# A change to a kernel

A Trainium2 kernel in raw Bass. Each change is traced through the code before it is run; then its result is given, and at the end why.

## The inputs

The reference program's inputs, by name, type and shape:

~~~text
x: float32 [8, 256, 512]
ctx_2048: float32 [8, 256, 512]
L0_xattn_Wq: float32 [256, 256]
L0_xattn_bq: float32 [256]
L0_xattn_Wk: float32 [256, 256]
L0_xattn_bk: float32 [256]
L0_xattn_Wv: float32 [256, 256]
L0_xattn_bv: float32 [256]
L0_xattn_Wo: float32 [256, 256]
L0_xattn_bo: float32 [256]
L0_ffn_rms_weight: float32 [512]
L0_ffn_router_w: float32 [512, 8]
L0_ffn_w_gate: float32 [8, 512, 256]
L0_ffn_w_up: float32 [8, 512, 256]
L0_ffn_w_down: float32 [8, 256, 512]
L0_ffn_sw_gate: float32 [512, 256]
L0_ffn_sw_up: float32 [512, 256]
L0_ffn_sw_down: float32 [256, 512]
~~~

## The kernel

This version passes the check below. Parts that the changes do not touch are left out, as marked.

~~~python
from contextlib import ExitStack
import concourse.bass as bass
from concourse import mybir
ALU = mybir.AluOpType
ACT = mybir.ActivationFunctionType
BF16 = mybir.dt.bfloat16
F32 = mybir.dt.float32
F32R = mybir.dt.float32r
I32 = mybir.dt.int32
AX_X = mybir.AxisListType.X
P = 128
B, C, T = 8, 256, 512
KCH = 16
SCALE = float(KCH) ** -0.5
HALVES = 2 * B
HH = 8
CT = C // P
# ... lines 18 to 36 left out
E, F, D = 8, 256, T
FT, DT = F // P, D // P
NTILE = B * C // P
TOPK = 2
BLOCKS = NTILE * TOPK + E - 1
GT = 4
GROUPS = NTILE // GT
STORED = 12
YCUT = 2
DY = D // YCUT
def xattn_ffn_kernel(nc, x, ctxt, wqkv_t, wo_t, bias_cols, rms_w, router_t, gate_up, down,
                     sh_gate_up, sh_down, *outs):
    x_t = x.rearrange("b (o p) t -> b p o t", p=P)
    c_t = ctxt.rearrange("b (o p) t -> b p o t", p=P)
    parts_dram = nc.dram_tensor("parts_dram", [NBUF, 2, PARTS, P, T], F32, kind="Internal").ap()
    den_dram = nc.dram_tensor("den_dram", [HH, T], F32, kind="Internal").ap()
    rec_dram = nc.dram_tensor("rec_dram", [HH, T], F32, kind="Internal").ap()
    num_dram = nc.dram_tensor("num_dram", [HH // GH, GH, KCH, T], F32, kind="Internal").ap()
    h_rows = nc.dram_tensor("h_rows", [NTILE * P + P, D], F32, kind="Internal").ap()
    out_t = [out[0:NTILE * P, :].rearrange("(n p) t -> n p t", p=P) for out in outs]
    rows_dram = nc.dram_tensor("rows_dram", [NBUF, PARTS, HH * TT, P], F32, kind="Internal").ap()
    with ExitStack() as outer:
        def sem(name):
# ... lines 60 to 66 stand in the diff
        attn_high = [sb("attn_high0", [P, T], F32R)]
        stats = sb("stats", [P, B * CT, 6])
        mv = sb("mv", [P, B * CT, 2])
        rstd = sb("rstd", [P, B * CT])
        rs_a = sb("rs_a", [P, B * CT])
        rs_b = sb("rs_b", [P, B * CT])
        rs_c = sb("rs_c", [P, B * CT])
        with ExitStack() as same_place:
            pv_raw = sb("pv_raw", [P, 2, HH // GH, T], F32, same_place)
        act_parts = sb("act_parts", [P, 2 * HH // GH * T], F32R)
# ... lines 77 to 99 stand in the diff
            rows_or_down = sb("rows_or_down", [P, NTILE * D], F32, same_place)
        stacks = sb("stacks", [P, NTILE * D], F32R)
        with ExitStack() as same_place:
            early = sb("early", [P, NTILE * D], F32, same_place)
        down_high = sb("down_high", [P, NTILE * D], F32R)
        front_ps = outer.enter_context(nc.psum_tensor("front_ps", [P, 3, T], F32))
        tr_ps = front_ps[:, 0:2, :]
        lg_ps = front_ps[:, 2, 0:NTILE * E].rearrange("p (t e) -> p t e", e=E)
        h_all = rows_or_down[:, :].rearrange("p (t d) -> p t d", d=D)
        ht_all = early[:, :].rearrange("p (g a t) -> p g a t", a=DT, t=GT * P)
        ht_high = stacks[:, :].rearrange("p (g a t) -> p g a t", a=DT, t=GT * P)
        ht_low = down_high[:, :].rearrange("p (g a t) -> p g a t", a=DT, t=GT * P)
        pick_rows = zeros[:, F:F + P].rearrange("p (i m) -> p i m", i=2)
        pick_ready = sem("pick_ready")
        sh_high_ready = sem("sh_high_ready")
        sh_split = sem("sh_split")
        ht_high_ready = sem("ht_high_ready")
# ... lines 117 to 123 left out
        attn_ctx = ExitStack()
        def asb(name, shape, dt=F32):
            return sb(name, shape, dt, attn_ctx)
# ... lines 127 to 139 left out
        with ExitStack() as same_place:
            w_t = sb("w_t", [P, 3, CT, C], F32, same_place)
        w_parts = asb("w_parts", [P, 2 * 3 * CT * C], F32R)
        w_low, w_high = (w_parts[:, 3 * CT * C * i:3 * CT * C * (i + 1)].rearrange("p (i o c) -> p i o c", i=3, c=C) for i in range(2))
        sh_gu_high = w_parts[:, 0:DT * 2 * F].rearrange("p (a f) -> p a f", a=DT)
        sh_gu_low = c_high[:, :, :, :].rearrange("p i o t -> p (i o t)").rearrange("p (a f) -> p a f", a=DT)
# ... lines 146 to 149 left out
        w_o_high = asb("w_o_high", [P, CT, C], F32R)
        w_o_low = asb("w_o_low", [P, CT, C], F32R)
# ... lines 152 to 171 left out
        x_loaded = [sem(f"x_loaded{b}") for b in range(B)]
# ... lines 173 to 235 left out
        def halves_at(pieces, u):
            for i, units in enumerate(pieces):
                if u in units:
                    return i, [j for j, unit in enumerate(units) if unit == u]
# ... lines 240 to 243 left out
        def value_batch(s):
            return s // 2 + 1 if s % 2 == 0 and s // 2 + 1 < B else None
# ... lines 246 to 256 left out
        def values_before(s):
            return 2 * min((s - 1) // 2 + 2, B) if s > 0 else 2
# ... lines 259 to 262 left out
        LAST = CT * (B - 1)
# ... lines 264 to 292 left out
        def rec_in(sp, n):
            sp.wait_ge(rec_written, 16 * (n + 1))
            sp.dma_start(recip[:, :], rec_dram.rearrange("h (o t) -> h o t", o=1).broadcast_to([HH, KCH, T])
                         ).then_inc(rec_loaded, 16)
        def project_out(pe, b, o, kt, bank):
# ... lines 298 to 302 left out
            if kt == 0 and (b > 0 or o > 0) and not (b == B - 1 and o > 0):
                pe.wait_ge(x1_ready, X1_START + 2 * b + o)
            cols = slice(o * P, (o + 1) * P)
            if b < B - 2:
# ... lines 307 to 309 left out
                for j, (w, a) in enumerate(((w_o_high, attn_high[kt][:, :]), (w_o_high, attn_low[:, b % 2, kt, :]),
                                            (w_o_low, attn_high[kt][:, :]))):
                    mm = nc.tensor.matmul(bank, w[:, kt, cols], a, start=(kt == 0 and j == 0),
                                          stop=(kt == CT - 1 and j == PRODUCTS - 1))
            else:
                mm = nc.tensor.matmul(bank, w_o[:, kt, cols], attn[:, b % 2, kt, :],
# ... lines 316 to 322 left out
        def row_stats(dve, lo, hi):
            for b in range(lo // CT, hi // CT):
                dve.wait_ge(x_loaded[b], 16)
                for t in range(CT * b, CT * (b + 1)):
                    last = nc.vector.bn_stats(stats[:, t, :], x_sb[:, t, :])
# ... lines 328 to 360 left out
        def divide(eng, n):
# ... lines 362 to 364 left out
            eng.tensor_tensor(half, half, recip[:, :], ALU.mult).then_inc(attn_ready, 1)
        def residual(dve, b, o, bank):
            dve.wait_ge(y_ready, 2 * b + o + 1)
            t = CT * b + o
            nc.vector.scalar_tensor_tensor(out=x_sb[:, t, :], in0=bank, scalar=bo_all[:, o:o + 1],
                                           in1=x_sb[:, t, :], op0=ALU.add, op1=ALU.add).then_inc(x1_ready, 1)
# ... lines 371 to 373 left out
        def make_h(dve, t):
            nc.vector.scalar_tensor_tensor(out=h_all[:, t, :], in0=x_sb[:, t, :], scalar=mv[:, t, 0:1], in1=rms_bc[:, :],
                                           op0=ALU.subtract, op1=ALU.mult).then_inc(h_part, 1)
            dve.wait_ge(h_part, t + 1)
            nc.vector.tensor_scalar(h_all[:, t, :], h_all[:, t, :], rstd[:, t:t + 1], None, ALU.mult).then_inc(h_ready, 1)
        def ht_of(t):
            return ht_all[:, t // GT, :, t % GT * P:(t % GT + 1) * P]
        def turned_h(t):
            return tr_ps[:, t % 2, :].rearrange("p (a t) -> p a t", a=DT)
        def turn_h(pe, t):
# ... lines 384 to 390 left out
            for a in range(DT):
                mm = nc.tensor.transpose(tr_ps[:, t % 2, a * P:(a + 1) * P], h_all[:, t, a * P:(a + 1) * P], ident[:, :])
            mm.then_inc(h_turned, 1)
        def logits(pe, t):
            pe.wait_ge(ht_ready, t + 1)
            for a in range(DT):
                mm = nc.tensor.matmul(lg_ps[:, t, :], ht_all[:, t // GT, a, t % GT * P:(t % GT + 1) * P], w_rt[:, a, :],
                                      start=(a == 0), stop=(a == DT - 1))
            mm.then_inc(lg_ready, 1)
        def rows_high(act, g, pieces):
            act.wait_ge(h_stored[g], 16 * GT)
            act.wait_ge(h_turned, GT * (g + 1))
            act.wait_ge(ht_ready, GT * (g + 1))
            nc.scalar.activation(ht_high[:, g, pieces, :], ht_all[:, g, pieces, :], ACT.Copy).then_inc(ht_high_ready, 1)
        def rows_low(dve, g, pieces, ready):
            dve.wait_ge(ht_high_ready, ready)
            dve.wait_ge(lg_ready, GT * (g + 1))
            nc.vector.tensor_tensor(ht_low[:, g, pieces, :], ht_all[:, g, pieces, :], ht_high[:, g, pieces, :].bitcast(F32),
                                    ALU.subtract).then_inc(ht_split, 1)
        def store_h(pool, t):
            pool.wait_ge(h_ready, t + 1)
            nc.gpsimd.dma_start(h_rows[t * P:(t + 1) * P, :], h_all[:, t, :]).then_inc(h_stored[t // GT], 16)
# ... lines 413 to 423 left out
        with nc.Block() as block:
            @block.sync
            def _(sp):
                sp.dma_start(x_sb[:, 0:CT, :], x_t[0]).then_inc(x_loaded[0], 16)
# ... lines 428 to 430 left out
                sp.dma_start(w_o[:, :, :], wo_t).then_inc(wo_loaded, 16)
                def load_x(lo, hi):
                    for b in range(lo, hi):
                        sp.dma_start(x_sb[:, CT * b:CT * b + CT, :], x_t[b]).then_inc(x_loaded[b], 16)
# ... lines 435 to 476 left out
                load_x(4, B)
                for s in range(HALVES):
# ... lines 479 to 502 left out
                    if s == HALVES - 3:
                        sp.wait_ge(y_ready, CT * (B - 2))
                        sp.dma_start(rms_bc[:, :], rms_w.rearrange("(o d) -> o d", o=1).broadcast_to([P, D])).then_inc(front_loaded, 16)
                        sp.dma_start(w_rt[:, :, :], router_t).then_inc(front_loaded, 16)
                        sp.wait_ge(qk_ready, 2 * HALVES)
                        sp.wait_ge(v_ready, 2 * B)
                        sp.dma_start(sh_gu[:, :, :], sh_gate_up).then_inc(shared_loaded, 16)
                        sp.dma_start(sh_dn[:, :, :], sh_down).then_inc(shared_loaded, 16)
            @block.gpsimd
            def _(pool):
# ... lines 513 to 526 left out
                def low(n, i):
                    pool.wait_ge(high_ready, 2 * n + i + 1)
                    nc.gpsimd.tensor_tensor(parts[:, i, 1, :], qk32[:, i, :], parts[:, i, 0, :].bitcast(F32),
                                            ALU.subtract).then_inc(low_ready, 1)
                def normalize(b):
# ... lines 532 to 535 left out
                    for ct in range(CT):
                        t = CT * b + ct
                        last = nc.gpsimd.tensor_scalar(xn[:, ct, :], x_sb[:, t, :], mv[:, t, 0:1], rstd[:, t:t + 1],
                                                       ALU.subtract, ALU.mult)
                    last.then_inc(xn_ready, 1)
                def split_xn(b):
                    pool.wait_ge(xn_ready, b + 1)
                    nc.gpsimd.tensor_copy(xn_high[:, :, :], xn).then_inc(xn_high_ready, 1)
                    pool.wait_ge(xn_high_ready, b - 1)
                    nc.gpsimd.tensor_tensor(xn_low, xn, xn_high[:, :, :].bitcast(F32), ALU.subtract).then_inc(xn_split, 1)
                def split_attn(b):
                    pool.wait_ge(attn_ready, ATTN_START + 2 * (b + 1))
                    if b == 0:
                        pool.wait_ge(dump_cleared, 16 * (1 + YCUT))
# ... lines 550 to 552 left out
                    for kt in range(CT):
                        half = attn[:, b % 2, kt, :]
                        nc.gpsimd.tensor_copy(attn_high[kt][:, :], half).then_inc(attn_high_ready, 1)
                        pool.wait_ge(attn_high_ready, CT * b + kt + 1)
                        nc.gpsimd.tensor_tensor(attn_low[:, b % 2, kt, :], half, attn_high[kt][:, :].bitcast(F32),
                                                ALU.subtract).then_inc(attn_split, 1)
                def split_c(b):
                    pool.wait_ge(c_loaded[b % 2], 16 * (b // 2 + 1))
                    nc.gpsimd.tensor_copy(c_high[:, b % 2, :, :], c_sb[:, b % 2, :, :]).then_inc(c_high_ready, 1)
                    pool.wait_ge(c_high_ready, b - 1)
                    nc.gpsimd.tensor_tensor(c_low[:, b % 2, :, :], c_sb[:, b % 2, :, :], c_high[:, b % 2, :, :].bitcast(F32),
                                            ALU.subtract).then_inc(c_split, 1)
                def split_w(i, lo, hi):
                    nc.gpsimd.tensor_copy(w_high[:, lo:hi, :, :], w_t[:, lo:hi, :, :]).then_inc(w_high_ready, 1)
                    pool.wait_ge(w_high_ready, i + 1)
                    nc.gpsimd.tensor_tensor(w_low[:, lo:hi, :, :], w_t[:, lo:hi, :, :], w_high[:, lo:hi, :, :].bitcast(F32),
                                            ALU.subtract).then_inc(w_split, 1)
# ... lines 570 to 576 left out
                for s in range(HALVES):
                    if out_batch(s) is not None and out_batch(s) < B - 2:
                        split_attn(out_batch(s))
                    b = (s + 4) // 2
                    if s % 2 == 0 and b < B:
# ... lines 582 to 587 left out
                    if s % 2 == 0 and b < B:
# ... lines 589 to 596 left out
                    if s == 1:
                        pool.wait_ge(wo_loaded, 16)
                        nc.gpsimd.tensor_copy(w_o_high[:, :, :], w_o[:, :, :]).then_inc(wo_high_ready, 1)
                        pool.wait_ge(wo_high_ready, 1)
                        nc.gpsimd.tensor_tensor(w_o_low[:, :, :], w_o[:, :, :], w_o_high[:, :, :].bitcast(F32),
                                                ALU.subtract).then_inc(wo_split, 1)
                    if s == HALVES - 2:
                        pool.wait_ge(y_ready, CT * (B - 2))
                        nc.gpsimd.memset(zeros[:, :], 0.0).then_inc(zeros_ready, 1)
                    if s == HALVES - 2:
                        pool.wait_ge(shared_loaded, 16 * 2)
                        for a in range(DT):
                            nc.gpsimd.tensor_copy(sh_gu_high[:, a, :], sh_gu[:, a, :]).then_inc(sh_high_ready, 1)
                            pool.wait_ge(sh_high_ready, a + 1)
                            nc.gpsimd.tensor_tensor(sh_gu_low[:, a, :], sh_gu[:, a, :], sh_gu_high[:, a, :].bitcast(F32),
                                                    ALU.subtract).then_inc(sh_split, 1)
                    if s == HALVES - 1:
                        for t in range(2 * GT):
# ... lines 615 to 617 left out
                    if s == HALVES - 1:
                        for t in range(2 * GT, STORED):
                            store_h(pool, t)
                    if s == 1:
                        pool.wait_ge(zeros_ready, 1)
                        nc.gpsimd.dma_start(h_rows[NTILE * P:, :], zeros[:, :]).then_inc(dump_cleared, 16)
                        for i in range(YCUT):
                            nc.gpsimd.dma_start(outs[i][NTILE * P:, :], zeros[:, 0:DY]).then_inc(dump_cleared, 16)
                pool.wait_ge(dump_cleared, 16 * (1 + YCUT))
            @block.scalar
            def _(act):
# ... lines 629 to 634 left out
                def v_copy(b, r):
# ... lines 636 to 639 left out
                    for half in range(2):
                        last = nc.scalar.activation(v_t[(2 * b + half) % NBUF][:, 2 * r:2 * r + 2, :, 0:KCH],
                                                    pieces[:, :, half, :, :], ACT.Copy)
# ... lines 643 to 662 left out
                def pv_copy(g0):
# ... lines 664 to 667 left out
                    nc.scalar.activation(pv_raw[:, g0 // 2 % 2, g0 % 2, :], pv_ps[:, :], ACT.Copy).then_inc(pv_copied, 1)
# ... lines 669 to 692 left out
            def _(pe):
# ... lines 694 to 699 left out
                def project_qk(n, i, kts=range(CT)):
# ... lines 701 to 722 left out
                    else:
                        if i == 0:
                            pe.wait_ge(w_split, 1)
                            pe.wait_ge(c_split, b - 1)
                            high, low = c_high[:, b % 2, :, :], c_low[:, b % 2, :, :]
                        else:
                            pe.wait_ge(xn_split, b - 1)
                            high, low = xn_high, xn_low
                        for kt in kts:
                            for j, (w, src) in enumerate(((w_high, high), (w_high, low), (w_low, high))):
# ... lines 733 to 736 left out
                def project_v(b, r, tiles=(0, 1)):
# ... lines 738 to 744 left out
                    for i in tiles:
# ... lines 746 to 748 left out
                        here, there = slice(st * P, (st + 1) * P), proj_ps[:, C * i:C * (i + 1)]
                        for kt in range(CT):
# ... lines 751 to 753 left out
                            else:
                                for j, (src, w) in enumerate(((c_high, w_high), (c_high, w_low), (c_low, w_high))):
# ... lines 756 to 822 left out
                for o in range(CT):
                    for kt in range(CT):
                        mm = nc.tensor.matmul(st_ps[:, 0, o:o + 1], w_o[:, kt, o * P:(o + 1) * P], bv_col[:, kt:kt + 1],
# ... lines 826 to 887 left out
            def _(dve):
                def normalize(b):
                    if b > 0:
                        dve.wait_ge(qk_ready, 4 * b)
                    for ct in range(CT):
                        t = CT * b + ct
                        last = nc.vector.tensor_scalar(xn[:, ct, :], x_sb[:, t, :], mv[:, t, 0:1], rstd[:, t:t + 1],
                                                       ALU.subtract, ALU.mult)
# ... lines 896 to 909 left out
                def max_parts(i, units):
# ... lines 911 to 915 left out
                    nc.vector.tensor_tensor(nm_parts[0:units, 1, :], proj_ps[0:units, 0:P], nm_parts[0:units, 0, :].bitcast(F32),
                                            ALU.subtract).then_inc(nm_parts_ready, 1)
                nc.vector.memset(zeros[:, :], 0.0).then_inc(zeros_ready, 1)
                nc.vector.memset(recip[:, :], 0.0).then_inc(attn_ready, ATTN_START)
# ... lines 920 to 943 left out
                def row_stats_of(b, o):
                    t = CT * b + o
                    dve.wait_ge(x1_ready, X1_START + t + 1)
                    nc.vector.bn_stats(stats[:, t, :], x_sb[:, t, :]).then_inc(stats_ready, 1)
                found = UNITS + AHEAD
                for s in range(HALVES):
                    for u in range(0, UNITS, TILES):
# ... lines 951 to 956 left out
                        if s == 3 and u == 20:
                            row_variance(dve, 4 * CT, B * CT)
                        if s == 3 and u == 22:
                            rstd_guess(dve, 4 * CT, B * CT)
                        if s == 3 and u in (24, 26, 28):
                            rstd_step(dve, 4 * CT, B * CT, (u - 24) // 2, scale_ready if u == 28 else None)
# ... lines 963 to 972 left out
                        if s == HALVES - 2 and u == 0:
                            dve.wait_ge(stats_ready, EARLY)
                            dve.wait_ge(xn_ready, B)
# ... lines 976 to 981 left out
                        if e == 0:
# ... lines 983 to 986 left out
                            dve.wait_ge(v_ready, 2 * B)
# ... lines 988 to 995 left out
                        if e == EARLY:
                            dve.wait_ge(st_ready, UNITS * (HALVES - 1) + 1)
                            dve.wait_ge(dump_cleared, 16 * (1 + YCUT))
# ... lines 999 to 1001 left out
                            token_scale(dve, EARLY, LAST)
                        if e is not None and 1 <= e <= EARLY:
                            dve.wait_ge(h_turned, e)
                            nc.vector.tensor_copy(ht_of(e - 1), turned_h(e - 1)).then_inc(ht_ready, 1)
        attn_ctx.close()
        token_ctx = ExitStack()
        def tsb(name, shape, dt=F32):
            return sb(name, shape, dt, token_ctx)
        def tps(name, shape, dt=F32):
            return token_ctx.enter_context(nc.psum_tensor(name, shape, dt))
        w_gu = tsb("w_gu", [P, E, DT, 2 * F])
        w_dn = rows_or_down[:, :].rearrange("p (e a d) -> p e a d", e=E, a=FT)
        w_dn_low = stacks[:, :].rearrange("p (e a d) -> p e a d", e=E, a=FT)
        w_dn_high = down_high[:, :].rearrange("p (e a d) -> p e a d", e=E, a=FT)
        silu_g = attn[:, 0, :, :]
        sh_act = pv_raw
# ... lines 1018 to 1025 stand in the diff
        small = tsb("small", [P, 12, NTILE])
        blk = tsb("blk", [P, 48, E])
        blk_e = tsb("blk_e", [P, 64])
        blk_i = tsb("blk_i", [P, 64], I32)
        SLOTS = TOPK * NTILE
        VALS = 5
        slot_i = tsb("slot_i", [P, 4, SLOTS], I32)
        iota_i = tsb("iota_i", [P, P], I32)
        iota = tsb("iota", [P, 64])
        iota_bf = tsb("iota_bf", [P, P], BF16)
        ids_i = tsb("ids_i", [P, NTILE + 1], I32)
        dump = tsb("dump", [P, 1])
        rank = tsb("rank", [P, E])
        wf = rt[:, 3, :, :].rearrange("p t e -> p (t e)")[:, 0:2 * SLOTS].rearrange("p (i s) -> p i s", i=2)
        place = tsb("place", [P, 2, SLOTS], BF16)
        vals = tsb("vals", [P, SLOTS, VALS], BF16)
        found = rt[:, 0:2, :, :].rearrange("p i t e -> p (i t e)")[:, 0:VALS * BLOCKS].rearrange("p (v k) -> p v k", v=VALS)
        weight = tsb("weight", [P, BLOCKS])
        row_i = tsb("row_i", [P, BLOCKS], I32)
        GROUP = GT * D
        KEPT = 6
        free = rows_or_down[:, 0:2 * GROUP].bitcast(BF16)
        in_block = free[:, 0:SLOTS * VALS * BLOCKS].rearrange("p (n v k) -> p n v k", v=VALS, k=BLOCKS)
        is_block = free[:, SLOTS * VALS * BLOCKS:SLOTS * (VALS + 1) * BLOCKS].rearrange("p (n k) -> p n k", k=BLOCKS)
        in_part = rows_or_down[:, 2 * GROUP:3 * GROUP].bitcast(BF16)[:, 0:SLOTS * P].rearrange("p (n q) -> p n q", q=P)
        chosen = tsb("chosen", [P, NTILE, E], BF16)
        before = tsb("before", [P, P], BF16)
        ones_bf = tsb("ones_bf", [P, P], BF16)
        cnt_all = tps("cnt_all", [P, D])
        cnt_ps = cnt_all[:, 0:2 * NTILE * E].rearrange("p (i t e) -> p i t e", i=2, e=E)
        found_ps = cnt_all[:, 2 * NTILE * E:2 * NTILE * E + VALS * BLOCKS]
        big_ps = tps("big_ps", [P, 4, 2 * F])
        gu_ps = big_ps[:, 0, :]
        last_num, last_den = big_ps[:, 3, :], cnt_all[:, :]
        at_ps = big_ps[:, 1, 0:FT * P].rearrange("p (a t) -> p a t", a=FT)
        y_ps = big_ps[:, 2:4, :]
# ... lines 1062 to 1067 stand in the diff
        actH_ready = sem("actH_ready")
        const_ready = sem("const_ready")
        ids_ready = sem("ids_ready")
        gap_ready = sem("gap_ready")
        egap_ready = sem("egap_ready")
        chosen_ready = sem("chosen_ready")
        cnt_ready = sem("cnt_ready")
        places_ready = sem("places_ready")
        found_ready = sem("found_ready")
        blocks_ready = sem("blocks_ready")
        row_ready = sem("row_ready")
        shgu_ready = sem("shgu_ready")
        shsilu_done = sem("shsilu_done")
        shact_ready = sem("shact_ready")
        shdn_ready = sem("shdn_ready")
# ... lines 1083 to 1088 stand in the diff
        act_ready = sem("act_ready")
        act_turned = sem("act_turned")
        actT_ready = sem("actT_ready")
        dn_ready = sem("dn_ready")
        y_copied = sem("y_copied")
# ... lines 1094 to 1100 stand in the diff
                for e in range(1, E):
                    sp.dma_start(w_gu[:, e, :, :], gate_up[e]).then_inc(wgu_loaded, 16)
                def store_base(t):
                    sp.wait_ge(shared_added, t + 1)
                    for i in range(YCUT):
                        sp.dma_start(out_t[i][t], x_sb[:, t, DY * i:DY * (i + 1)]
                                     ).then_inc(base_first if t < 2 * RING else base_rest, 16)
                for t in range(2 * RING):
                    store_base(t)
                sp.wait_ge(found_ready, 1)
# ... lines 1111 to 1119 stand in the diff
                sp.wait_ge(base_rest, 16 * YCUT * (NTILE - 2 * RING))
            @block.gpsimd
            def _(pool):
                nc.gpsimd.iota(iota_i[:, :], [[1, P]], base=0, channel_multiplier=0).then_inc(const_ready, 1)
                nc.gpsimd.memset(ones_bf[:, :], 1.0).then_inc(const_ready, 1)
                nc.gpsimd.iota(ids_i[:, :], [[P, NTILE + 1]], base=0, channel_multiplier=1).then_inc(ids_ready, 1)
                pool.wait_ge(const_ready, 2)
                nc.gpsimd.affine_select(out=before[:, :], in_=ones_bf[:, :], compare_op=ALU.is_ge, fill=0.0,
                                        base=-1, pattern=[[1, P]], channel_multiplier=-1).then_inc(const_ready, 1)
                for t in range(STORED, NTILE):
                    store_h(pool, t)
                def gather(k):
                    if k >= RING:
                        pool.wait_ge(in_turned, k - RING + 1)
                    nc.gpsimd.indirect_dma_start(
                        h_in[:, k % RING, :], None, h_rows,
                        bass.IndirectOffsetOnAxis(ap=row_i[:, k:k + 1], axis=0)).then_inc(in_loaded[k % RING], 16)
                pool.wait_ge(row_ready, 1)
                for g in range(GROUPS):
                    pool.wait_ge(h_stored[g], 16 * GT)
                pool.wait_ge(base_first, 16 * YCUT * 2 * RING)
                for k in range(RING):
                    gather(k)
                pool.wait_ge(dump_cleared, 16 * (1 + YCUT))
                pool.wait_ge(base_rest, 16 * YCUT * (NTILE - 2 * RING))
                for k in range(BLOCKS):
                    pool.wait_ge(y_copied, k + 1)
                    for i in range(YCUT):
                        if k >= 1:
                            pool.wait_ge(y_added[i], 16 * k)
                        nc.gpsimd.indirect_dma_start(
                            outs[i], bass.IndirectOffsetOnAxis(ap=row_i[:, k:k + 1], axis=0),
                            y_sb[:, k % RING, DY * i:DY * (i + 1)], None, compute_op=ALU.add).then_inc(y_added[i], 16)
                    if k + RING < BLOCKS:
                        gather(k + RING)
                for i in range(YCUT):
                    pool.wait_ge(y_added[i], 16 * BLOCKS)
            @block.scalar
            def _(act):
                def turn_h(t):
                    act.wait_ge(h_turned, t + 1)
                    nc.scalar.activation(ht_of(t), turned_h(t), ACT.Copy).then_inc(ht_ready, 1)
# ... lines 1162 to 1166 left out
                everything = slice(0, DT)
                rows_high(act, 1, everything)
                silu(0)
                rows_high(act, 2, everything)
                silu(1)
                for t in range(EARLY, NTILE):
                    turn_h(t)
                rows_high(act, 3, everything)
                silu(2)
                act.wait_ge(gap_ready, 1)
                nc.scalar.activation(small[:, 3, :], small[:, 2, :], ACT.Exp).then_inc(egap_ready, 1)
                for j in range(3, FT * GROUPS):
                    silu(j)
                for e in range(E):
                    act.wait_ge(wdn_loaded[e], 16)
                    nc.scalar.activation(w_dn_high[:, e, :, :], w_dn[:, e, :, :], ACT.Copy).then_inc(wdn_high, 1)
                def turn_in(k):
# ... lines 1184 to 1191 stand in the diff
                        for i in range(YCUT):
                            act.wait_ge(y_added[i], 16 * (k - RING + 1))
                    nc.scalar.activation(y_sb[:, k % RING, :], y_ps[:, k % 2, :], ACT.Copy,
                                         scale=weight[:, k:k + 1]).then_inc(y_copied, 1)
                turn_in(0)
                act.wait_ge(base_first, 16 * YCUT * 2 * RING)
                act.wait_ge(row_ready, 1)
                for k in range(BLOCKS):
                    act.wait_ge(gu_ready, k + 1)
                    if k >= 1:
                        act.wait_ge(act_ready, k)
                    else:
                        act.wait_ge(shact_ready, FT * GROUPS)
                    nc.scalar.activation(silu_g[:, 0, 0:F], gu_ps[:, 0:F], ACT.Silu).then_inc(silu_done, 1)
                    if k + 1 < BLOCKS:
# ... lines 1207 to 1212 stand in the diff
                def shared_gates(j, which=(0, 1)):
                    g, c = j // FT, j % FT
                    if j == 0:
                        pe.wait_ge(sh_split, DT)
                    pe.wait_ge(ht_split, DT + g)
                    if j >= 2:
                        pe.wait_ge(shact_ready, j - 1)
                    for i in which:
                        cols = slice(i * F + c * P, i * F + (c + 1) * P)
                        for a in range(DT):
                            for p, (w, h) in enumerate(((sh_gu_high, ht_high), (sh_gu_high, ht_low), (sh_gu_low, ht_high))):
                                mm = nc.tensor.matmul(big_ps[:, 2 * (j % 2) + i, :], w[:, a, cols], h[:, g, a, :],
                                                      start=(a == 0 and p == 0), stop=(a == DT - 1 and p == PRODUCTS - 1))
                    if 1 in which:
                        mm.then_inc(shgu_ready, 1)
                def shared_down(t):
                    g = t // GT
                    pe.wait_ge(shact_ready, FT * (g + 1))
# ... lines 1231 to 1234 left out
                    for c in range(FT):
                        mm = nc.tensor.matmul(tr_ps[:, t % 2, :], sh_act[:, g % 2, c, t % GT * P:(t % GT + 1) * P],
                                              sh_dn[:, c, :], start=(c == 0), stop=(c == FT - 1))
                    mm.then_inc(shdn_ready, 1)
                def out_last(o):
                    pe.wait_ge(ht_ready, EARLY - 1 + o)
                    for kt in range(CT):
                        project_out(pe, B - 1, o, kt, tr_ps[:, o, :])
                def last_half():
                    pe.wait_ge(pick_ready, 1)
                    pe.wait_ge(pv_copied, 2 * HALVES)
                    for i, bank in enumerate((last_num, last_den)):
# ... lines 1247 to 1265 left out
                for t in range(GT):
# ... lines 1267 to 1276 left out
                shared_down(GT)
                shared_down(GT + 1)
# ... lines 1279 to 1284 left out
                shared_down(GT + 2)
                shared_down(GT + 3)
                shared_gates(7)
                for t in range(2 * GT, 3 * GT):
                    shared_down(t)
                for t in range(3 * GT, NTILE):
                    shared_down(t)
                def turn_in(k):
                    pe.wait_ge(in_loaded[k % RING], 16 * (k // RING + 1))
                    if k >= 2:
                        pe.wait_ge(inT_ready, k - 1)
                    else:
                        pe.wait_ge(shared_added, NTILE - 1 + k)
                    for a in range(DT):
                        mm = nc.tensor.transpose(tr_ps[:, k % 2, a * P:(a + 1) * P], h_in[:, k % RING, a * P:(a + 1) * P],
                                                 ident[:, :])
                    mm.then_inc(in_turned, 1)
                def down(k, expert):
                    pe.wait_ge(actT_ready, k + 1)
                    if k == 0:
                        pe.wait_ge(wdn_low, E)
                    if k >= 2:
                        pe.wait_ge(y_copied, k - 1)
                    for a in range(FT):
                        for i, (act, w) in enumerate(((act_high, w_dn_high), (act_high, w_dn_low), (act_low, w_dn_high))):
                            mm = nc.tensor.matmul(y_ps[:, k % 2, :], act[:, a, :], w[:, bass.ds(expert, 1), a, :],
                                                  start=(a == 0 and i == 0), stop=(a == FT - 1 and i == PRODUCTS - 1))
                    mm.then_inc(dn_ready, 1)
                def turn_act(k):
                    pe.wait_ge(act_ready, k + 1)
                    if k >= 1:
                        pe.wait_ge(actT_ready, k)
                    for a in range(FT):
                        mm = nc.tensor.transpose(at_ps[:, a, :], act_gu[:, a * P:(a + 1) * P], ident[:, :])
                    mm.then_inc(act_turned, 1)
                expert_reg = [pe.alloc_register(f"expert_reg{i}") for i in range(2)]
                def load_expert(k):
                    pe.reg_load(expert_reg[k % 2], blk_i[0:1, k:k + 1])
                def expert_of(k):
                    return pe.snap(expert_reg[k % 2], min_val=0, max_val=E - 1)
                pe.wait_ge(blocks_ready, 1)
# ... lines 1326 to 1338 stand in the diff
                    if k + 1 < BLOCKS:
                        turn_in(k + 1)
                    if k >= 1:
                        down(k - 1, expert_of(k - 1))
                    if k + 1 < BLOCKS:
                        load_expert(k + 1)
                turn_act(BLOCKS - 1)
                down(BLOCKS - 1, expert_of(BLOCKS - 1))
            @block.vector
            def _(dve):
                V = nc.vector
                def shared_act(j):
                    g, c = j // FT, j % FT
                    dve.wait_ge(shsilu_done, j + 1)
                    if g >= 2:
                        dve.wait_ge(shdn_ready, GT * (g - 1))
                    V.tensor_tensor(sh_act[:, g % 2, c, :], silu_g[:, j % 2, :], big_ps[:, 2 * (j % 2) + 1, :],
                                    ALU.mult).then_inc(shact_ready, 1)
                def shared_add(t):
                    dve.wait_ge(shdn_ready, t + 1)
                    V.tensor_tensor(x_sb[:, t, :], x_sb[:, t, :], tr_ps[:, t % 2, :], ALU.add).then_inc(shared_added, 1)
                everything = slice(0, DT)
                make_h(dve, EARLY)
                dve.wait_ge(last_ready, 1)
                V.reciprocal(recip[:, :], last_den).then_inc(recip_ready, 1)
                dve.wait_ge(recip_ready, 1)
                dve.wait_ge(x1_ready, X1_START + CT * (B - 2))
                V.tensor_tensor(attn[:, 1, 1, :], last_num, recip[:, :], ALU.mult).then_inc(attn_ready, 1)
# ... lines 1367 to 1372 left out
                chained(dve, V.tensor_scalar(rank[:, :], iota[:, 0:E], -1.0, float(E), ALU.mult, ALU.add))
                dve.wait_ge(ids_ready, 1)
                V.tensor_copy(dump[:, :], ids_i[:, NTILE:NTILE + 1])
                rows_low(dve, 1, everything, DT + 1)
                shared_act(0)
                for o in range(CT):
                    residual(dve, B - 1, o, tr_ps[:, o, :])
                    dve.wait_ge(x1_ready, X1_START + LAST + o + 1)
                    chained(dve, V.bn_stats(stats[:, LAST + o, :], x_sb[:, LAST + o, :]))
# ... lines 1382 to 1385 left out
                rows_low(dve, 2, everything, DT + 2)
                def by_expert(ap):
                    return ap.rearrange("p (t o) -> p t o", o=1).broadcast_to([P, NTILE, E])
                def by_tile(ap):
                    return ap.rearrange("p (o e) -> p o e", o=1).broadcast_to([P, NTILE, E])
# ... lines 1391 to 1403 left out
                V.tensor_tensor(small[:, 2, :], small[:, 1, :], small[:, 0, :], ALU.subtract).then_inc(gap_ready, 1)
# ... lines 1405 to 1407 left out
                rows_low(dve, 3, everything, DT + 3)
# ... lines 1409 to 1420 left out
                chained(dve, V.tensor_tensor(blk[:, 0:NTILE, :],
                                             total.rearrange("p (o e) -> p o e", o=1).broadcast_to([P, NTILE, E]),
                                             blk_e[:, 0:NTILE].rearrange("p (t o) -> p t o", o=1).broadcast_to([P, NTILE, E]),
# ... lines 1424 to 1428 left out
                for s in (1, 2, 4):
                    V.tensor_copy(dst[:, 0:s], src[:, 0:s])
                    chained(dve, V.tensor_tensor(dst[:, s:E], src[:, s:E], src[:, 0:E - s], ALU.add))
                    src, dst = dst, (spare if dst is na else na)
                ends, first = src, dst
                chained(dve, V.tensor_tensor(first, ends, nb, ALU.subtract))
                chained(dve, V.tensor_scalar(first, first, float(P), None, ALU.mult))
                chained(dve, V.tensor_tensor(POS, run, TOT, ALU.subtract))
                chained(dve, V.tensor_tensor(POS, POS, by_tile(first), ALU.add))
                chained(dve, V.tensor_tensor(POS, POS, cnt_ps[:, 0, :, :], ALU.add))
                for c, m in enumerate((M1, M2)):
# ... lines 1440 to 1448 left out
                for c in range(TOPK):
                    done = V.tensor_tensor(slot_i[:, 3, c * NTILE:(c + 1) * NTILE], ids_i[:, 0:NTILE],
                                           slot_i[:, 2, c * NTILE:(c + 1) * NTILE], ALU.subtract)
# ... lines 1452 to 1462 left out
                chained(dve, V.tensor_tensor(wf[:, 1, :], wf[:, 0, :], vals[:, :, 2], ALU.subtract))
                chained(dve, V.tensor_copy(vals[:, :, 3], wf[:, 1, :]))
                chained(dve, V.tensor_tensor(vals[:, :, 4], wf[:, 1, :], vals[:, :, 3], ALU.subtract))
                dve.wait_ge(shgu_ready, 2 * FT)
                chained(dve, V.tensor_tensor(is_block, iota_bf[:, 0:BLOCKS].rearrange("p (o k) -> p o k", o=1).broadcast_to([P, SLOTS, BLOCKS]),
                                             by_slot(place[:, 1, :], BLOCKS), ALU.is_equal))
                shared_act(4)
                for v in range(VALS):
                    V.tensor_tensor(in_block[:, :, v, :], is_block, by_slot(vals[:, :, v], BLOCKS), ALU.mult)
                    if v == VALS - 2:
                        shared_act(5)
                dve.wait_ge(shgu_ready, 3 * FT)
# ... lines 1475 to 1478 left out
                chained(dve, V.tensor_tensor(blk[:, 0:BLOCKS, 0:E - 1],
                                             iota[:, 0:BLOCKS].rearrange("p (t o) -> p t o", o=1).broadcast_to([P, BLOCKS, E - 1]),
                                             ends[:, 0:E - 1].rearrange("p (o e) -> p o e", o=1).broadcast_to([P, BLOCKS, E - 1]),
                                             ALU.is_ge))
                chained(dve, V.tensor_reduce(blk_e[:, 0:BLOCKS], blk[:, 0:BLOCKS, 0:E - 1], AX_X, ALU.add))
                V.tensor_copy(blk_i[:, 0:BLOCKS], blk_e[:, 0:BLOCKS]).then_inc(blocks_ready, 1)
# ... lines 1485 to 1489 left out
                chained(dve, V.scalar_tensor_tensor(out=found[:, 0, :], in0=found[:, 0, :], scalar=16.0, in1=found[:, 1, :],
                                                    op0=ALU.mult, op1=ALU.add))
                chained(dve, V.tensor_tensor(found[:, 2, :], found[:, 2, :], found[:, 3, :], ALU.add))
                V.tensor_tensor(weight[:, :], found[:, 2, :], found[:, 4, :], ALU.add)
                V.tensor_scalar(row_i[:, :], found[:, 0, :], dump[:, 0:1], None, ALU.add).then_inc(row_ready, 1)
                shared_act(7)
                def split_down(e):
                    dve.wait_ge(wdn_high, e + 1)
                    V.tensor_tensor(w_dn_low[:, e, :, :], w_dn[:, e, :, :], w_dn_high[:, e, :, :].bitcast(F32),
                                    ALU.subtract).then_inc(wdn_low, 1)
                for e in range(E):
                    shared_add(NTILE - E + e)
                    split_down(e)
                def turn_copy(k):
                    dve.wait_ge(act_turned, k + 1)
                    if k >= 1:
                        dve.wait_ge(dn_ready, k)
# ... lines 1507 to 1519 stand in the diff
    import numpy as np
    import concourse.bacc as bacc
    from concourse.bass_utils import run_bass_kernel_spmd
    def turned(w):
        return np.asarray(w).T.reshape(CT, P, C).transpose(1, 0, 2)
    def by_channel(a):
        cut = a.reshape(*a.shape[:-1], CT, PAIRS, TILES, KCH)
        return np.moveaxis(cut, (-1, -2, -3), (-3, -2, -1)).reshape(a.shape)
    def column(b):
        return np.asarray(b).reshape(CT, P).T
    wk, wq, wv, wo = (turned(inputs[f"L0_xattn_W{n}"]) for n in "kqvo")
    bk, bq, bv, bo = (np.asarray(inputs[f"L0_xattn_b{n}"]) for n in "kqvo")
    laid = {
        "x": inputs["x"], "ctx_2048": inputs["ctx_2048"],
        "wqkv_t": np.stack([by_channel(wk), by_channel(wq), wv], axis=1),
        "wo_t": wo,
        "bias_cols": np.stack([column(by_channel(bk)), column(by_channel(bq)), column(bo), column(bv)], axis=1),
# ... lines 1537 to 1543 left out
    laid["gate_up"] = np.concatenate([by_row(inputs["L0_ffn_w_gate"]), by_row(inputs["L0_ffn_w_up"])], axis=-1)
# ... lines 1545 to 1553 left out
    for i in range(YCUT):
        args.append(nc.dram_tensor(f"out_{i}", (B * C + P, DY), F32, kind="ExternalOutput").ap())
    xattn_ffn_kernel(nc, *args)
    r = run_bass_kernel_spmd(nc, [arrays], core_ids=[0])
    return np.concatenate([r.results[0][f"out_{i}"][:B * C] for i in range(YCUT)], axis=-1).reshape(B, C, T)
~~~

## The check

Each version is built for the chip and then run in the instruction-level simulator with its race detector on. The run must end, and the outputs must be finite and agree with the reference within bounds. A version can fail by a data race, a semaphore race, a deadlock, NaN or inf, wrong values, a read of memory that it has not written, or a refusal by the build. The simulator fills memory that was never written with NaN and refuses most reads of bytes that still belong to an earlier tile. The race detector takes semaphore waits and drains, with what follows from them, as order. Queue order serves between TensorE's matmuls and transposes, except in the row-tile case below; on another engine it does not order a compute instruction's write after an earlier compute instruction's read, whatever the distance. It also counts as data races, when nothing orders them, two engines on one PSUM bank and 32-partition quadrant, reads included; two matmuls from different row tiles of one tiling mode into one bank and quadrant; and two Pool instructions in which different Q7 cores both read or both write the same 16 partitions, the cores being counted from each operand's start partition. A wait on an engine's compute instruction covers its earlier compute instructions. Most reads of SBUF or PSUM bytes last written under another tensor's name are refused, padding included.

## Change 1, to the kernel above

~~~diff
--- before.py
+++ after.py
@@ -60,7 +60,10 @@
             return outer.enter_context(nc.semaphore(name))
         def sb(name, shape, dt=F32, stack=outer):
             return stack.enter_context(nc.sbuf_tensor(name, shape, dt))
-        x_sb = sb("x_sb", [P, B * CT, T])
+        with ExitStack() as same_place:
+            x_sb = sb("x_sb", [P, B * CT, T], F32, same_place)
+        ring = sb("ring", [P, B * CT // 2, T])
+        gate_high = sb("gate_high", [P, E, 2 * F], F32R)
         ident = sb("ident", [P, P])
         with ExitStack() as same_place:
             zeros = sb("zeros", [P, D], F32, same_place)
@@ -77,23 +80,28 @@
         with ExitStack() as same_place:
             attn = sb("attn", [P, 2, CT, T], F32, same_place)
         attn_low = sb("attn_low", [P, 2, CT, T], F32R)
-        recip = sb("recip", [P, T])
+        with ExitStack() as same_place:
+            recip = sb("recip", [P, T], F32, same_place)
+        rows_in_parts = sb("rows_in_parts", [P, 2, 2 * P], F32R)
         den = sb("den", [P, HH * T // P])
         bo_all = sb("bo_all", [P, CT])
         bias = sb("bias", [P, 4, CT])
         bqk, bo_col, bv_col = bias[:, 0:2, :], bias[:, 2, :], bias[:, 3, :]
-        w_o = sb("w_o", [P, CT, C])
         warm = sb("warm", [P, 1])
-        with ExitStack() as same_place:
-            sh_gu = sb("sh_gu", [P, DT, 2 * F], F32, same_place)
-        c_high = sb("c_high", [P, 2, CT, T], F32R)
-        with ExitStack() as same_place:
-            sh_dn = sb("sh_dn", [P, FT, D], F32, same_place)
-        xn_high = sb("xn_high", [P, CT, T], F32R)
-        w_rt = sb("w_rt", [P, DT, E])
-        with ExitStack() as same_place:
-            rms_bc = sb("rms_bc", [P, D], F32, same_place)
-        attn_high += [sb("attn_high1", [P, T], F32R)]
+        with ExitStack() as gate_place:
+            w_o = sb("w_o", [P, CT, C], F32, gate_place)
+            with ExitStack() as same_place:
+                sh_gu = sb("sh_gu", [P, DT, 2 * F], F32, same_place)
+            c_high = sb("c_high", [P, 2, CT, T], F32R, gate_place)
+            with ExitStack() as same_place:
+                sh_dn = sb("sh_dn", [P, FT, D], F32, same_place)
+            xn_high = sb("xn_high", [P, CT, T], F32R, gate_place)
+            w_rt = sb("w_rt", [P, DT, E], F32, gate_place)
+            with ExitStack() as same_place:
+                rms_bc = sb("rms_bc", [P, D], F32, same_place)
+            attn_high += [sb("attn_high1", [P, T], F32R, gate_place)]
+        gate_low = sb("gate_low", [P, E, 2 * F], F32R)
+        gate_rest = sb("gate_rest", [P, DT * E])
         front_loaded = sem("front_loaded")
         shared_loaded = sem("shared_loaded")
         with ExitStack() as same_place:
@@ -1018,8 +1026,9 @@
         act_gu = zeros[:, 0:F]
         act_high, act_low = (act_parts[:, F * i:F * (i + 1)].rearrange("p (a t) -> p a t", a=FT) for i in range(2))
         RING = 4
-        h_in = x_sb[:, 0:RING, :]
-        y_sb = x_sb[:, RING:2 * RING, :]
+        h_in = ring[:, 0:RING, :]
+        y_sb = ring[:, RING:2 * RING, :]
+        in_high, in_low = (rows_in_parts[:, i, :].rearrange("p (r t) -> p r t", t=P) for i in range(2))
         h_t = attn[:, 1, :, :].rearrange("p r (a t) -> p r a t", a=DT)
         NR = 8
         rt = tsb("rt", [P, NR, NTILE, E])
@@ -1062,6 +1071,7 @@
         last_ready = sem("last_ready")
         recip_ready = sem("recip_ready")
         wgu_loaded = sem("wgu_loaded")
+        wgu0_loaded = sem("wgu0_loaded")
         wdn_loaded = [sem(f"wdn_loaded{e}") for e in range(E)]
         wdn_high = sem("wdn_high")
         wdn_low = sem("wdn_low")
@@ -1083,6 +1093,10 @@
         shared_added = sem("shared_added")
         in_loaded = [sem(f"in_loaded{i}") for i in range(RING)]
         in_turned = sem("in_turned")
+        inH_ready = sem("inH_ready")
+        inL_ready = sem("inL_ready")
+        gate_cut = sem("gate_cut")
+        gate_split = sem("gate_split")
         inT_ready = sem("inT_ready")
         gu_ready = sem("gu_ready")
         silu_done = sem("silu_done")
@@ -1094,7 +1108,9 @@
         y_added = [sem(f"y_added{i}") for i in range(YCUT)]
         base_first = sem("base_first")
         base_rest = sem("base_rest")
-        OUT_AFTER = GT - 1
+        PARTS_FROM = 5
+        def cut_in(k):
+            return range(3 * k - 3, min(3 * k, E)) if 1 <= k <= 3 else ()
         with nc.Block() as block:
             @block.sync
             def _(sp):
@@ -1111,9 +1127,9 @@
                 for e in range(KEPT):
                     sp.dma_start(w_dn[:, e, :, :], down[e]).then_inc(wdn_loaded[e], 16)
                 sp.wait_ge(shgu_ready, FT * GROUPS)
+                sp.dma_start(w_gu[:, 0, :, :], gate_up[0]).then_inc(wgu0_loaded, 16)
                 for e in range(KEPT, E):
                     sp.dma_start(w_dn[:, e, :, :], down[e]).then_inc(wdn_loaded[e], 16)
-                sp.dma_start(w_gu[:, 0, :, :], gate_up[0]).then_inc(wgu_loaded, 16)
                 for t in range(2 * RING, NTILE):
                     store_base(t)
                 sp.wait_ge(base_first, 16 * YCUT * 2 * RING)
@@ -1184,8 +1200,11 @@
                     act.wait_ge(in_turned, k + 1)
                     if k >= 2:
                         act.wait_ge(gu_ready, k - 1)
-                    nc.scalar.activation(h_t[:, k % 2, :, :], tr_ps[:, k % 2, :].rearrange("p (a t) -> p a t", a=DT),
-                                         ACT.Copy).then_inc(inT_ready, 1)
+                    turned = tr_ps[:, k % 2, :].rearrange("p (a t) -> p a t", a=DT)
+                    n = 1 if k >= PARTS_FROM else 0
+                    if n > 0:
+                        nc.scalar.activation(in_high[:, k % 2, :], turned[:, 0, :], ACT.Copy).then_inc(inH_ready, 1)
+                    nc.scalar.activation(h_t[:, k % 2, n:DT, :], turned[:, n:DT, :], ACT.Copy).then_inc(inT_ready, 1)
                 def y_copy(k):
                     act.wait_ge(dn_ready, k + 1)
                     if k >= RING:
@@ -1207,6 +1226,10 @@
                         turn_in(k + 1)
                     if k >= 1:
                         y_copy(k - 1)
+                    if k == 1:
+                        act.wait_ge(base_rest, 16 * YCUT * (NTILE - 2 * RING))
+                    for e in cut_in(k):
+                        nc.scalar.activation(gate_high[:, e, :], w_gu[:, e, 0, :], ACT.Copy).then_inc(gate_cut, 1)
                 y_copy(BLOCKS - 1)
             @block.tensor
             def _(pe):
@@ -1326,13 +1349,20 @@
                 pe.wait_ge(shact_ready, FT * GROUPS)
                 load_expert(0)
                 turn_in(0)
-                pe.wait_ge(wgu_loaded, 16 * E)
+                pe.wait_ge(wgu_loaded, 16 * (E - 1))
+                pe.wait_ge(wgu0_loaded, 16)
                 for k in range(BLOCKS):
                     expert = expert_of(k)
+                    if k >= PARTS_FROM:
+                        pe.wait_ge(act_ready, k)
+                        pe.wait_ge(inL_ready, k - PARTS_FROM + 1)
+                        pe.wait_ge(gate_split, E)
+                        for i, (h, w) in enumerate(((in_high, gate_high), (in_high, gate_low), (in_low, gate_high))):
+                            nc.tensor.matmul(gu_ps[:, :], h[:, k % 2, :], w[:, bass.ds(expert, 1), :], start=(i == 0), stop=False)
                     if k >= 1:
                         turn_act(k - 1)
                     pe.wait_ge(inT_ready, k + 1)
-                    for a in range(DT):
+                    for a in range(1 if k >= PARTS_FROM else 0, DT):
                         mm = nc.tensor.matmul(gu_ps[:, :], h_t[:, k % 2, a, :], w_gu[:, bass.ds(expert, 1), a, :],
                                               start=(a == 0), stop=(a == DT - 1))
                     mm.then_inc(gu_ready, 1)
@@ -1507,13 +1537,23 @@
                     V.tensor_copy(act_high, at_ps[:, :, :]).then_inc(actH_ready, 1)
                     dve.wait_ge(actH_ready, k + 1)
                     V.tensor_tensor(act_low, at_ps[:, :, :], act_high.bitcast(F32), ALU.subtract).then_inc(actT_ready, 1)
+                def split_in(k):
+                    dve.wait_ge(inH_ready, k - PARTS_FROM + 1)
+                    V.tensor_tensor(in_low[:, k % 2, :], tr_ps[:, k % 2, 0:P], in_high[:, k % 2, :].bitcast(F32),
+                                    ALU.subtract).then_inc(inL_ready, 1)
                 for k in range(BLOCKS):
                     if k >= 1:
                         turn_copy(k - 1)
+                    for e in cut_in(k - 1):
+                        dve.wait_ge(gate_cut, e + 1)
+                        V.tensor_tensor(gate_low[:, e, :], w_gu[:, e, 0, :], gate_high[:, e, :].bitcast(F32),
+                                        ALU.subtract).then_inc(gate_split, 1)
                     dve.wait_ge(silu_done, k + 1)
                     if k >= 1:
                         dve.wait_ge(act_turned, k)
                     V.tensor_tensor(act_gu[:, :], silu_g[:, 0, 0:F], gu_ps[:, F:2 * F], ALU.mult).then_inc(act_ready, 1)
+                    if PARTS_FROM <= k + 1 < BLOCKS:
+                        split_in(k + 1)
                 turn_copy(BLOCKS - 1)
         token_ctx.close()
 def kernel(**inputs):
~~~

### Trace

1. Hunks in order.
- `x_sb` is freed at once. `ring` [P,8,512] and `gate_high` [P,8,512] F32R take its place.
- `recip` is freed, and `rows_in_parts` [P,2,256] F32R overlays it.
- `w_o`, `c_high`/`sh_gu`, `xn_high`/`sh_dn`, `w_rt` and `rms_bc`/`attn_high1` go into `gate_place`. `gate_low` and `gate_rest` overlay them, and `warm` moves.
- `h_in` and `y_sb` become `ring` views. `in_high` and `in_low` are new.
- New semaphores are `wgu0_loaded`, `inH_ready`, `inL_ready`, `gate_cut` and `gate_split`.
- `OUT_AFTER` goes, while `PARTS_FROM = 5` and `cut_in` come.
- SP loads `w_gu[:, 0]` earlier, on its own semaphore.
- ACT `turn_in` splits its PSUM copy in two from k = 5. The ACT loop adds a `base_rest` wait and the gate copies.
- PE adds three F32R products into `gu_ps` for k >= 5 and starts the plain products at a = 1.
- DVE adds the `gate_low` subtractions and `split_in`, which reads `tr_ps`.

2. Bytes. `x_sb` is 16*512*4 = 32768, and `ring` plus `gate_high` are 16384 + 16384. `recip` is 2048, and `rows_in_parts` is 2*256*4 = 2048. The gate place holds w_o 2048 + c_high 8192 + xn_high 4096 + w_rt 128 + attn_high1 2048 = 16512. `gate_low` 16384 + `gate_rest` 128 is also 16512. There is no growth.

3. Does `ring` overwrite live `x_sb` tiles? It covers tiles 0 to 7. The gathers wait `base_first` >= 16*2*8 = 256, and ACT waits the same before its loop, so the stores of t < 8 have read those tiles. Later reads of `h_in` and `y_sb` use the name `ring`, and their writers (gather, `y_copy`) do too.

4. Does `gate_high` overwrite tiles 8 to 15 too early? ACT at k = 1 runs `act.wait_ge(base_rest, 16 * YCUT * (NTILE - 2 * RING))`, which is 256, before its first gate copy. Those stores followed `shared_added`. This holds.

5. Gate loops. `cut_in(1)` = 0..2, `cut_in(2)` = 3..5, `cut_in(3)` = 6..7, eight in all. DVE takes them at k = 2, 3, 4 with `gate_cut` waits e+1. `gate_split` reaches 8, and PE asks for E = 8 from k = 5. ACT's reads of `w_gu[:, e, 0, :]` come after `gu_ready` >= 2. PE raised that only after `wgu_loaded` 16*7 and `wgu0_loaded` 16, so the loads have landed. The early load of expert 0 still follows `sp.wait_ge(shgu_ready, FT * GROUPS)`, which protects the `sh_gu_high` bytes in `w_parts` should the two overlap.

6. Does `gate_low` overwrite live data? `sh_dn` and `sh_gu_low` were read by PE before `shdn_ready` 16, which DVE waited for in `shared_add(15)`. The `w_o` readers end in `y_ready`, waited in `residual`. `rms_bc` is read by the first instruction of `make_h`, and the `h_part` wait follows it. The `w_rt` readers end in `lg_ready`, waited by `rows_low`. Every one is ordered before DVE's k = 2.

7. `recip` is last read by the DVE product that raises `attn_ready`. The first write of `in_high` is in ACT's `turn_in(5)`, after `act_ready` >= 4, a later DVE instruction. A wait on it covers the earlier read. For `in_low`, DVE waits on `inH_ready`, itself behind that ACT wait.

8. Matmul operands: `h[:, k % 2, :]` is [P,128], the weight slice is [P,1,512], and the output is one bank of 512 fp32. The i = 0 product starts the group, and a = 1..3 have start False, so one group stays open with one clear. The writers of `gate_high`, `gate_low`, `in_high` and `in_low` write F32R tensors. DVE has one PSUM input in `split_in`, which is legal.

9. PE at k = 5: `act_ready` 5 shows that DVE has read `gu_ps` for block 4 and, through `silu_done`, that ACT has too. Waiting for `inL_ready` 1 needs DVE k = 4, `act_ready` 5 and then `split_in(5)`. That needs `inH_ready` 1 from ACT k = 4, `in_turned` 6, and PE's `turn_in(5)` at k = 4, already issued. No cycle. At the last trip `PARTS_FROM <= k + 1 < BLOCKS` stops at block 38, BLOCKS being 16*2+7 = 39, and ACT's `turn_in` stops there too.

10. Bank sharing at block 5. `tr_ps = front_ps[:, 0:2, :]`, so `tr_ps[:, 1, :]` is 512 fp32, exactly one 2 KiB bank, over all four quadrants. ACT runs two reads of it:
`nc.scalar.activation(in_high[:, k % 2, :], turned[:, 0, :], ACT.Copy).then_inc(inH_ready, 1)` and then
`nc.scalar.activation(h_t[:, k % 2, n:DT, :], turned[:, n:DT, :], ACT.Copy).then_inc(inT_ready, 1)`.
DVE runs `dve.wait_ge(inH_ready, k - PARTS_FROM + 1)` and reads `tr_ps[:, k % 2, 0:P]`. Is the second ACT read ordered against the DVE read?

11. DVE's waits before `split_in(5)` are `act_turned` 4, `silu_done` 5 and `inH_ready` 1. ACT's `silu` for block 4 and the `in_high` copy both precede the `h_t` copy, so none covers it. `act_turned` is raised by PE's `turn_act(3)` at k = 4, which precedes `turn_in(5)`. DVE never waits for `inT_ready`. In the other direction, ACT waits between its two copies for nothing. Its next `act_ready` wait comes after the `h_t` copy.

12. The columns are disjoint (0 to 127 against 128 to 511), but the bank and quadrants are the same. The Trainium skill's PSUM page states that a ScalarE read with a VectorE read on one bank and quadrant collides, disjoint columns included. `inH_ready` releases DVE just as ACT issues the longer second read, so overlap is likely in time as well. The check counts reads against reads, and the pair repeats for blocks 5 to 38.

13. Reuse of `tr_ps`: PE's `turn_in(7)` at k = 6 follows `inL_ready` 2 (block 6), which covers DVE's read of block 5, and `inT_ready` 6 covers ACT. `in_high[:, 1]` is rewritten at block 7 after `gu_ready` 6, so the block 5 matmuls are done. Both are ordered.

14. `OUT_AFTER` is removed. No printed line uses it, and the calls of `out_last` lie in left-out lines, so nothing is concluded from it.

15. Weighing: space, overlays, counts and the accumulation group hold. One fault stands on every schedule: the ACT `h_t` copy and the DVE `split_in` read share a `tr_ps` bank with no order. The forecast is a data race of the PSUM bank kind, first met at block 5.

Verdict before the run: it fails with a data race (chance of passing: 4 in 100).

### Result

The version failed with a data race.

~~~text
PsumBankConflict: PSUM bank conflict (core 0): DVE READ(front_ps) and the earlier Activation READ(front_ps) both use PSUM bank 1, partitions 0-31, and nothing orders them: the earlier instruction is Activation instruction #671 and engine DVE is only synchronized with Activation instructions through #670.
Prior Instruction I-8376 : ACT Activation out=[dt.float32@attn_set+1664:[[2048, 128], [1, 384]]] in=[dt.float32@front_ps_set+640:[[1536, 128], [1, 384]], 0, 1, 0] func=ActivationFunctionType.Copy  update:S[inT_ready]++1
Current Instruction I-12416 : DVE TensorTensor wait:S[inH_ready]>=1 out=[dt.float32r@rows_in_parts_set+384:[[512, 128], [1, 128]]] in=[dt.float32@front_ps_set+512:[[1536, 128], [1, 128]], dt.float32@rows_in_parts_set+128:[[512, 128], [1, 128]]] op=AluOpType.subtract  update:S[inL_ready]++1
~~~

## Trying a fix

Steps 10 to 12 found this: Activation #671 is block 5's `h_t` copy raising `inT_ready`; `inH_ready` orders DVE's `split_in(5)` only through #670, the `in_high` copy. Bank 1 is `tr_ps[:, 1, :]`. DVE must also wait for that block's `inT_ready`.

~~~diff
--- before.py
+++ after.py
@@ -1540,4 +1540,5 @@
                 def split_in(k):
                     dve.wait_ge(inH_ready, k - PARTS_FROM + 1)
+                    dve.wait_ge(inT_ready, k + 1)
                     V.tensor_tensor(in_low[:, k % 2, :], tr_ps[:, k % 2, 0:P], in_high[:, k % 2, :].bitcast(F32),
                                     ALU.subtract).then_inc(inL_ready, 1)
~~~

`turn_in(k)` raises `inT_ready` once per block, so k + 1 counts block k's `h_t` copy, and both ACT reads precede the DVE read. ACT issues `turn_in(k + 1)` before anything that needs `split_in(k + 1)`, so no cycle appears; for block 5 `turn_in(5)` itself waits only for `gu_ready` 4 and `in_turned` 6. Later increments follow on ACT. PE's rewrite of the bank already follows `inL_ready`. The remaining risk is a hidden fault in the overlays. Chance of passing: 88 in 100.

The patched version passed the check.

The pass confirms that the wait for `inT_ready` orders both ACT reads before DVE's read; it proves no other hunk alone, and the patched version was not run on a chip. The patch cures the fault. Another place is ACT's `turn_in`: with the `in_high` copy issued second, DVE's old wait would cover both reads.

## Why change 1 failed

Two engines must not access one PSUM bank and quadrant unordered, reads included. The rule comes from the Trainium skill's PSUM page, which measured ScalarE and VectorE reads together as `PSUM_COLLISION`, mostly with wrong data, where the two overlap. Before the change, DVE did not read `tr_ps` in the block loop, and ACT's single copy was its only reader there.

The trace in hindsight. Steps 10 to 12 decided it, and steps 10 and 12 hold: the bank rule was applied although the columns are disjoint. Step 11's list of DVE's waits is incomplete: at k = 4 DVE also waits for `gate_cut` up to 8, and `turn_copy(3)` waits for `dn_ready` 3 and `actH_ready` 4. ACT raises `gate_cut` 8 at its k = 3, before the `h_t` copy of block 5, and neither of the other two covers that copy, so the conclusion stands. Step 14 rested on left-out lines and concluded nothing; the build did get past the removed `OUT_AFTER`, since the simulator reached this conflict. The patched version keeps the overlays and the `gate_cut` order of steps 2 to 7, and it passed with them.

To carry over. When a change lets two engines access one PSUM bank and quadrant, as where one engine's copy is split in two and another engine reads after the first part, check that each access of the one is ordered against each access of the other, in either direction, even where both only read and the columns are disjoint.
